# A change to a kernel

A Trainium2 kernel in raw Bass. Each change is traced through the code before it is run; then its result is given, and at the end why.

## The inputs

From the reference program:

~~~python
kernel_name = 'mk_conv_attn_hybrid_d2_conv_nhwc128_e7f0a8'
~~~

The reference program's inputs, by name, type and shape:

~~~text
x: float32 [4, 64, 64, 128]
L0_conv_w_qkv: float32 [128, 384]
L0_conv_w_out: float32 [128, 128]
L0_conv_b_out: float32 [128]
L1_attn_W_qkv: float32 [384, 128]
L1_attn_W_out: float32 [128, 128]
L1_attn_b_out: float32 [128]
L1_attn_gn_w: float32 [128]
L1_attn_gn_b: float32 [128]
L1_ffn_router_w: float32 [128, 8]
L1_ffn_router_b: float32 [8]
L1_ffn_expert_w: float32 [8, 128, 128]
L1_ffn_expert_b: float32 [8, 128]
~~~

## The kernel

This version passes the check below. Parts that the changes do not touch are left out, as marked.

~~~python
import numpy as np
import concourse.bass as bass
from concourse import mybir
from contextlib import ExitStack
F32 = mybir.dt.float32
F32R = mybir.dt.float32r
U32 = mybir.dt.uint32
I32 = mybir.dt.int32
ALU = mybir.AluOpType
ACT = mybir.ActivationFunctionType
X_AX = mybir.AxisListType.X
P = 128
B = 4
N = 64 * 64
C = 128
T = N // P
H = 4
D = C // H
CH = 512
NCH = N // CH
TPB = CH // P
# ... lines 22 to 24 left out
SCALE1 = D ** -0.5
# ... lines 26 to 31 left out
HEADS = (range(LEAD), range(LEAD, H))
PART = (slice(0, LEAD * CH), slice(LEAD * CH, H * CH))
# ... lines 34 to 55 left out
    if first:
        return [jt - LAG] if jt >= LAG else []
    if jt < LAG:
        return [jt - LAG]
    return [] if jt == LAG else [0] if jt == LAG + 1 else [1, 2] if jt == LAG + 2 else [jt - LAG]
def held_before(jt):
    return max(w for w in range(jt - 12, jt) if not aside(w % T) and slot(w % T) == slot(jt))
def adds_until(j):
    if j < 0:
        return adds_until(T + j) - ADDS
    return 2 if j in (0, 2) else 4 if j in (1, 3) else 2 * (3 + ADDED.index(j))
HALF = T // 2
HCH = NCH // 2
NDVE = EXPERTS // 2
EBUF = 3
# ... lines 71 to 77 stand in the diff
    out_v = out.rearrange("b y z c -> (b y z c)").rearrange("(b p n) -> b p n", b=B, p=P)
    ctx = ExitStack()
    with ctx:
        def sb(name, shape, dt=F32, stack=ctx):
            return stack.enter_context(nc.sbuf_tensor(name, shape, dt))
        def sem(name):
            return ctx.enter_context(nc.semaphore(name))
        def settle(engine):
            engine.sem_inc(s_settled, 1)
        X = sb("X", [P, T, C])
        XT = sb("XT", [P, N])
        Q = sb("Q", [P, N])
        K = sb("K", [P, N])
        V = sb("V", [P, T, C])
        KE = sb("KE", [P, 3 * N])
        EA = sb("EA", [P, 2, H * CH])
        RM = sb("RM", [P, H, CH])
        XN = sb("XN", [P, T, C])
# ... lines 96 to 101 stand in the diff
        DACC = RM[:, :, :].rearrange("p h n -> p (h n)")
        ZX = RM[:, :, :].rearrange("p (k t) n -> p k t n", k=2)
        WQKV = sb("WQKV", [P, 3 * C])
        WOUT0 = sb("WOUT0", [P, C])
        WR = sb("WR", [P, EXPERTS])
        RB = sb("RB", [P, EXPERTS])
        BO0 = sb("BO0", [P, C])
        BO1 = sb("BO1", [P, C])
        GNW = sb("GNW", [P, C])
        GNB = sb("GNB", [P, C])
        EB = sb("EB", [P, TPB, C])
        WEXP = sb("WEXP", [P, EXPERTS, C])
        WQKV1 = sb("WQKV1", [P, 3 * C])
        WOUT1 = sb("WOUT1", [P, C])
        CONST = sb("CONST", [P, 6 * P])
        IDENT = CONST[:, 0:P]
        GAVG = CONST[:, P:2 * P]
        ONES = CONST[:, 2 * P:3 * P]
        NEG = CONST[:, 3 * P:4 * P]
        BLOCK = CONST[:, 4 * P:5 * P]
        RANK = CONST[:, 5 * P:5 * P + EXPERTS]
        ST = sb("ST", [P, T, 6])
        MV = sb("MV", [P, 2])
# ... lines 125 to 130 left out
        SMALL = sb("SMALL", [P, 16])
        KSUM = sb("KSUM", [P, 2])
        SS = sb("SS", [P, 2, NCH])
        MXS = sb("MXS", [P, NCH])
        RT = sb("RT", [P, T])
        RU = sb("RU", [P, T])
        RA = sb("RA", [P, T])
        RY = sb("RY", [P, T])
        MEAN = sb("MEAN", [P, T])
        FLAG = sb("FLAG", [P, 2], I32)
        NIL = sb("NIL", [P, 2, 2])
        PVC = sb("PVC", [P, CH])
        REC = sb("REC", [P, CH])
        SMC = sb("SMC", [P, CH])
        Z2 = sb("Z2", [P, 2, 2 * C])
        NM = sb("NM", [P, T])
# ... lines 147 to 152 stand in the diff
        GB = sb("GB", [P, C])
        L = sb("L", [P, T, EXPERTS])
        OH = sb("OH", [P, T, EXPERTS])
        TK = sb("TK", [P, T, EXPERTS])
        GT = sb("GT", [P, T, EXPERTS])
        G32 = sb("G32", [P, T, 32])
        GTT = sb("GTT", [P, NCH, P])
        R1 = sb("R1", [P, 4, T])
        BK8 = ctx.enter_context(nc.psum_tensor("BK8", [P, 8, CH], F32))
        BK = [BK8[:, i, :] for i in range(8)]
        PV, SM = BK[6], BK[7]
        s_settled = sem("s_settled")
        s_cmean = sem("s_cmean")
        s_centred = sem("s_centred")
        s_const = sem("s_const")
# ... lines 168 to 174 left out
        s_pre = sem("s_pre")
        s_cst = sem("s_cst")
        s_gm = sem("s_gm")
        s_gn = sem("s_gn")
# ... lines 179 to 214 left out
        s_z_a = sem("s_z_a")
        s_zT = sem("s_zT")
        s_zc = sem("s_zc")
        s_k1 = sem("s_k1")
        s_k1c = sem("s_k1c")
        s_k1m = sem("s_k1m")
        s_k1x = sem("s_k1x")
        s_k1e = sem("s_k1e")
        s_v1 = sem("s_v1")
        s_v1c = sem("s_v1c")
        s_q1 = sem("s_q1")
        s_q1s = sem("s_q1s")
        s_q1e = sem("s_q1e")
        s_q1r = sem("s_q1r")
        s_q1n = sem("s_q1n")
# ... lines 230 to 239 stand in the diff
        s_route = sem("s_route")
        s_rt = sem("s_rt")
        s_rte = sem("s_rte")
        s_gate = sem("s_gate")
        s_gtT = sem("s_gtT")
        s_gtc = sem("s_gtc")
        s_ebm = sem("s_ebm")
        s_eba = sem("s_eba")
        s_ex = sem("s_ex")
        s_comb = sem("s_comb")
        s_zx = sem("s_zx")
        s_zs = sem("s_zs")
# ... lines 252 to 258 stand in the diff
        def nth_even(c):
# ... lines 260 to 266 stand in the diff
            return EA[:, jt // 4 % 2, PART[p]] if aside(jt) else E[:, slot(jt), PART[p]]
        def head_exps(jt, h):
            columns = slice(h * CH, (h + 1) * CH)
            return EA[:, jt // 4 % 2, columns] if aside(jt) else E[:, slot(jt), columns]
        def scored(tile, p):
            first = bank(tile, HEADS[p][0])
            return BK8[:, first:first + len(HEADS[p]), :]
        k_order = (*range(HCH, NCH), *range(HCH))
        q_order = (*range(1, NCH), 0)
        block = ctx.enter_context(nc.Block())
        @block.sync
        def _(sp):
            loads = [(WQKV[:, :], w_qkv0), (WOUT0[:, :], w_out0), (WR[:, :], router_w),
                     (RB[:, :], router_b.partition_broadcast(P)), (BO0[:, :], b_out0.partition_broadcast(P)),
                     (BO1[:, :], b_out1.partition_broadcast(P)), (GNW[:, :], gn_w.partition_broadcast(P)),
                     (GNB[:, :], gn_b.partition_broadcast(P)), (CONST[:, :], consts),
                     (WQKV1[:, :], w_qkvT), (WOUT1[:, :], w_outT),
# ... lines 284 to 287 left out
            for s in range(TPB):
                sp.dma_start(EB[32 * s:32 * s + EXPERTS, s, :], expert_b).then_inc(s_eb, 16)
            def load_x(b):
                for i in range(4):
                    part = slice(i * T // 4 * C, (i + 1) * T // 4 * C)
                    sp.dma_start(XN[:, :, :].rearrange("p t c -> p (t c)")[:, part], x_v[b, :, part]).then_inc(s_x_in[i], 16)
            def store(b):
                for i in range(4):
                    part = slice(i * T // 4 * C, (i + 1) * T // 4 * C)
# ... lines 297 to 308 left out
        def _(pool):
# ... lines 310 to 314 left out
            pool.wait_ge(s_eb, TPB * 16)
            for b in range(batches):
# ... lines 317 to 323 left out
                for i in range(4):
                    part = slice(i * T // 4, (i + 1) * T // 4)
# ... lines 326 to 378 left out
                for i, c in enumerate(q_order):
                    pool.wait_ge(s_q1r, b * NCH + i + 1)
                    q = QE[:, c * CH:(c + 1) * CH].rearrange("p (g d) -> p g d", d=D)
                    r = QSUM[:, c * TPB * H:(c + 1) * TPB * H].unsqueeze(2).to_broadcast([P, TPB * H, D])
                    nc.gpsimd.tensor_tensor(q, q, r, ALU.mult).then_inc(s_q1n, 1)
# ... lines 384 to 397 left out
        def _(act):
            act.sem_inc(s_pvc, 1)
            for b in range(batches):
                if b == 0:
                    act.wait_ge(s_gn, b + 1)
                    for c in range(1, NCH, 2):
                        act.wait_ge(s_xT, b * NCH + c)
                        nc.scalar.activation(XT[:, c * CH:(c + 1) * CH], BK[c], ACT.Identity,
                                             bias=SMALL[:, 13:14], scale=SMALL[:, 12:13]).then_inc(s_xn_act, 1)
                    for i, c in enumerate(pre_order):
# ... lines 408 to 410 left out
                for i, c in enumerate(pre_order):
# ... lines 412 to 419 left out
                    if c % 2:
                        nc.scalar.activation(Q[:, c * CH:(c + 1) * CH], BK[c], ACT.Copy).then_inc(s_qh, 1)
                for i, c in enumerate(pre_order):
                    act.wait_ge(s_proj, b * (3 * NCH) + 2 * NCH + i + 1)
                    nc.scalar.activation(V[:, c * TPB:(c + 1) * TPB, :].rearrange("p t c -> p (t c)"), BK[c],
                                         ACT.Copy).then_inc(s_v, 1)
                def copy_out(after):
                    act.wait_ge(s_pv, after * T + HEAD)
                    act.wait_ge(s_ot, after)
                    nc.scalar.activation(PVC[:, :], PV, ACT.Copy).then_inc(s_pvc, 1)
                def exponentials(c):
                    for s in range(STEPS):
# ... lines 432 to 434 left out
                        if s == 2 * LAG + 2 and c:
                            act.wait_ge(s_sum, b * NCH + c)
                            nc.scalar.activation(SMC[:, :], PV, ACT.Copy).then_inc(s_smc, 1)
# ... lines 438 to 451 left out
                def transposed(done, c):
                    act.wait_ge(s_zT, b * (2 * NCH) + done * NCH + c + 1)
                    nc.scalar.activation(XT[:, c * CH:(c + 1) * CH], BK[c], ACT.Copy).then_inc(s_zc, 1)
                def normed(half):
                    act.wait_ge(s_ln, b * 2 + half + 1)
                    chunks = range(half * HCH, (half + 1) * HCH)
                    for c in chunks[1::2]:
                        for t in range(c * TPB, (c + 1) * TPB):
                            last = nc.scalar.activation(Z[:, t * C:(t + 1) * C], X[:, t, :], ACT.Identity,
                                                        bias=NM[:, t:t + 1], scale=RY[:, t:t + 1])
                        last.then_inc(s_z_a, 1)
                    for c in chunks:
                        transposed(0, c)
                def keys(c):
# ... lines 466 to 472 stand in the diff
                    chunks = range(half * HCH, (half + 1) * HCH)
                    normed(half)
                    for c in chunks:
                        keys(c)
                    if half == 0:
                        for c in chunks:
                            values1(c)
                def q_exponentials(chunks):
                    for c in chunks:
# ... lines 482 to 491 stand in the diff
                    nc.scalar.activation(kh, kh, ACT.Exp, bias=SMALL[:, 8:9],
                                         accum_out=KSUM[:, half:half + 1]).then_inc(s_k1e, 1)
                q_exponentials([2])
                for i, c in enumerate(k_order):
                    act.wait_ge(s_kT, b * NCH + i + 1)
                    nc.scalar.activation(KT[:, c * CH:(c + 1) * CH], BK[1 + i % HCH], ACT.Copy).then_inc(s_kTc, 1)
                    if 3 + i < NCH:
# ... lines 499 to 505 stand in the diff
                    nc.scalar.activation(part, BK[c], ACT.Copy).then_inc(s_x1, 1)
                def ratios():
                    ratio = R1[:, 3, :]
                    act.wait_ge(s_rt, b + 1)
                    nc.scalar.activation(ratio, ratio, ACT.Exp).then_inc(s_rte, 1)
                for c in range(NCH):
                    transposed(1, c)
                following = b + 1 < batches
                if following:
                    act.wait_ge(s_gn, b + 2)
                    for i in range(NCH):
                        act.wait_ge(s_xT, (b + 1) * NCH + i + 1)
                        nc.scalar.activation(VT[:, i * CH:(i + 1) * CH], window_bank(i), ACT.Identity,
                                             bias=SMALL[:, 13:14], scale=SMALL[:, 12:13]).then_inc(s_xv, 1)
                    for i in range(NCH):
# ... lines 521 to 523 left out
                        nc.scalar.activation(K[:, i * CH:(i + 1) * CH], window_bank(NCH + i), ACT.Copy).then_inc(s_kev, 1)
# ... lines 525 to 527 left out
                for t in range(T):
# ... lines 529 to 531 left out
                    for e in range(NDVE, EXPERTS):
                        k = slice((e - NDVE) * C, (e - NDVE + 1) * C)
                        last = nc.scalar.activation(ZX[:, t // 2 % 2, t % 2, k], expert_bank(t, 1)[:, k], ACT.Copy,
                                                    scale=GT[:, t, e:e + 1])
                    last.then_inc(s_zx, 1)
                    if following and t % TPB == TPB - 1:
                        c = t // TPB
# ... lines 539 to 541 left out
        def _(dve):
            v = nc.vector
            def chain(done, before):
                n = [0]
                def link(instruction):
                    n[0] += 1
                    instruction.then_inc(done, 1)
                    dve.wait_ge(done, before + n[0])
                return link, n
# ... lines 551 to 558 left out
            def statistics(c):
                for t in range(c * TPB, (c + 1) * TPB):
                    last = v.bn_stats(ST[:, t, :], X[:, t, :])
                return last
            def deviations(mix_link, half):
                tiles = slice(half * HALF, (half + 1) * HALF)
                me, qe, mo, qo = (ST[:, tiles, i] for i in (1, 2, 4, 5))
                ra, rt, ru = RA[:, 0:HALF], RT[:, 0:HALF], RU[:, 0:HALF]
                v.tensor_tensor(ru, qe, qo, ALU.add)
                mix_link(v.tensor_tensor(ra, me, mo, ALU.subtract))
# ... lines 569 to 571 left out
                rsqrt(mix_link, RY[:, tiles], ra, HALF)
            def layernorm(mix_link, half, last):
                mix_link(last)
                tiles = slice(half * HALF, (half + 1) * HALF)
                me, qe, mo, qo = (ST[:, tiles, i] for i in (1, 2, 4, 5))
                mean, ra, rt, ru = MEAN[:, tiles], RA[:, 0:HALF], RT[:, 0:HALF], RU[:, 0:HALF]
                v.tensor_tensor(mean, me, mo, ALU.add)
                v.tensor_tensor(ru, qe, qo, ALU.add)
                mix_link(v.tensor_tensor(ra, me, mo, ALU.subtract))
# ... lines 581 to 584 left out
                rsqrt(mix_link, RY[:, tiles], ra, HALF)
                v.scalar_tensor_tensor(NM[:, tiles], mean, -1.0, RY[:, tiles], ALU.mult, ALU.mult).then_inc(s_ln, 1)
                for c in range(half * HCH, (half + 1) * HCH, 2):
                    for t in range(c * TPB, (c + 1) * TPB):
                        last = v.tensor_scalar(Z[:, t * C:(t + 1) * C], X[:, t, :], MEAN[:, t:t + 1], RY[:, t:t + 1],
                                               ALU.subtract, ALU.mult)
                    last.then_inc(s_z_d, 1)
            group_link, group_n = chain(s_group, 0)
            def group_statistics(g):
                return v.bn_stats(GST[:, g, :], XN[:, :, g * PER:(g + 1) * PER])
            def group_rows(last):
# ... lines 596 to 599 left out
                group_link(v.tensor_tensor(GD[:, :], me, mo, ALU.subtract))
# ... lines 601 to 622 left out
            for b in range(batches):
                def group_norm(nb):
                    dve.wait_ge(s_gm, nb * 3 + 2)
                    pre_link(v.tensor_scalar(RA[:, 0:1], group_bank(nb)[:, G + 1:G + 2], -1.0, 1e-5, ALU.mult, ALU.add))
                    rsqrt(pre_link, SMALL[:, 12:13], RA[:, 0:1], 1)
                    v.tensor_tensor(SMALL[:, 13:14], group_bank(nb)[:, G:G + 1], SMALL[:, 12:13],
                                    ALU.mult).then_inc(s_gn, 1)
                if b == 0:
                    pre_link, pre_n = chain(s_pre, 0)
# ... lines 632 to 637 left out
                    group_norm(0)
                    dve.wait_ge(s_gn, 1)
                    for c in pre_order[1::2]:
                        dve.wait_ge(s_xT, c or NCH)
                        v.tensor_scalar(XT[:, c * CH:(c + 1) * CH], BK[c], SMALL[:, 12:13], SMALL[:, 13:14],
                                        ALU.mult, ALU.add).then_inc(s_xn_dve, 1)
                def q_maximum(i):
                    c = pre_order[i]
                    dve.wait_ge(s_sq, b * NCH + i + 1)
                    return v.reduce_max(MXS[:, c:c + 1], SQ[:, 1, c * CH:(c + 1) * CH], X_AX)
                if b == 0:
                    for i, c in enumerate(pre_order):
# ... lines 650 to 653 left out
                for i, c in enumerate(pre_order):
# ... lines 655 to 659 left out
                pre_link(q_maximum(NCH - 1))
                v.reduce_max(RA[:, 2:3], MXS[:, :], X_AX)
                pre_link(v.reduce_sum(RA[:, 0:2], SS[:, :, :], X_AX))
                pre_link(v.tensor_scalar(RA[:, 0:3], RA[:, 0:3], 1e-24, None, ALU.max))
                rsqrt(pre_link, SMALL[:, 6:9], RA[:, 0:3], 3)
                v.tensor_tensor(SMALL[:, 9:10], SMALL[:, 6:7], SMALL[:, 7:8], ALU.mult)
                pre_link(v.tensor_tensor(SMALL[:, 10:11], SMALL[:, 7:8], SMALL[:, 8:9], ALU.mult))
                v.tensor_tensor(SMALL[:, 14:15], SMALL[:, 10:11], RA[:, 2:3], ALU.mult).then_inc(s_bound, 1)
                first, others = slice(0, CH), slice(CH, N)
                v.tensor_scalar(Q[:, first], Q[:, first], SMALL[:, 9:10], None, ALU.mult).then_inc(s_qs, 1)
                dve.wait_ge(s_gm, b * 3 + 3)
                pre_link(v.reduce_max(SMALL[0:1, 15:16], BK[0][0:1, 0:H], X_AX))
                limit = SCALE1 * safe_bound / SCALE0
                v.tensor_scalar(FLAG[0:1, 0:1], SMALL[0:1, 15:16], limit, None, ALU.is_gt)
                v.tensor_scalar(FLAG[0:1, 1:2], SMALL[0:1, 15:16], limit, 0.0, ALU.is_gt, ALU.is_equal).then_inc(s_flag, 1)
                dve.wait_ge(s_qh, b * (NCH // 2) + NCH // 2)
                v.tensor_scalar(Q[:, others], Q[:, others], SMALL[:, 9:10], None, ALU.mult).then_inc(s_qs, 1)
                dve.wait_ge(s_flag, b + 1)
                dve.wait_ge(s_bias, b * 4 + 1)
                assert pre_n[0] == PRE_LINKS, pre_n
# ... lines 680 to 703 left out
                def attend(c, safe):
# ... lines 705 to 730 left out
                    for i, jt in enumerate(ADDED):
# ... lines 732 to 768 left out
                mix_link, mix_n = chain(s_mix, b * MIX_LINKS)
                dve.wait_ge(s_bias, b * 4 + 4)
                def onto_x(ready, done, c):
                    dve.wait_ge(ready, b * NCH + c + 1)
                    part = X[:, c * TPB:(c + 1) * TPB, :].rearrange("p t c -> p (t c)")
# ... lines 774 to 788 left out
                def k_maxima(chunks):
                    for c in chunks:
                        dve.wait_ge(s_k1c, b * NCH + c + 1)
                        v.reduce_max(MXS[:, c:c + 1], K[:, c * CH:(c + 1) * CH], X_AX).then_inc(s_k1m, 1)
                def q_shifted(chunks):
                    for c in chunks:
                        g = slice(c * TPB * H, (c + 1) * TPB * H)
                        dve.wait_ge(s_q1, b * NCH + c + 1)
                        q = BK[c].rearrange("p (g d) -> p g d", d=D)
                        e = QE[:, c * CH:(c + 1) * CH].rearrange("p (g d) -> p g d", d=D)
                        mix_link(v.reduce_max(QM[:, g], q, X_AX))
                        v.tensor_tensor(e, q, QM[:, g].unsqueeze(2).to_broadcast([P, TPB * H, D]),
                                        ALU.subtract).then_inc(s_q1s, 1)
                def q_summed(places):
                    for c in q_order[places]:
                        g = slice(c * TPB * H, (c + 1) * TPB * H)
                        dve.wait_ge(s_q1e, b * NCH + c + 1)
                        mix_link(v.reduce_sum(QSUM[:, g], QE[:, c * CH:(c + 1) * CH].rearrange("p (g d) -> p g d", d=D), X_AX))
                        v.reciprocal(QSUM[:, g], QSUM[:, g]).then_inc(s_q1r, 1)
                k_maxima(range(HCH))
                q_shifted(range(HCH // 2))
                k_maxima(range(HCH, NCH))
                dve.wait_ge(s_k1m, b * NCH + NCH)
                mix_link(v.reduce_max(SMALL[:, 10:11], MXS[:, :], X_AX))
                v.tensor_scalar(SMALL[:, 8:9], SMALL[:, 10:11], -1.0, None, ALU.mult).then_inc(s_k1x, 1)
                q_shifted(range(HCH // 2, HCH))
# ... lines 815 to 850 stand in the diff
                mix_link(v.tensor_tensor(AT2[:, :], AT[:, :], GA[:, :], ALU.mult))
                v.scalar_tensor_tensor(AT2[:, :], GB[:, :], 1.0 / H, AT2[:, :], ALU.mult, ALU.add).then_inc(s_at, 1)
                def half_statistics(half):
                    for c in range(half * HCH, (half + 1) * HCH):
                        dve.wait_ge(s_x1, b * NCH + c + 1)
                        last = statistics(c)
                    mix_link(last)
                half_statistics(0)
                deviations(mix_link, 0)
                for c in range(HCH, NCH):
                    onto_x(s_y2, s_x1, c)
                def over(x2):
                    return x2.unsqueeze(2).to_broadcast([P, T, EXPERTS])
                rank = RANK.unsqueeze(1).to_broadcast([P, T, EXPERTS])
                first, other, top, ratio = (R1[:, i, :] for i in range(4))
                def logits(half):
                    tiles = slice(half * HALF, (half + 1) * HALF)
                    bank = BK[7 * half][:, 0:HALF * EXPERTS].rearrange("p (t e) -> p t e", e=EXPERTS)
                    dve.wait_ge(s_route, b * 2 + half + 1)
                    return v.tensor_tensor(L[:, tiles, :], bank,
                                           RY[:, tiles].unsqueeze(2).to_broadcast([P, HALF, EXPERTS]), ALU.mult)
                def one_hot(best, onehot):
                    mix_link(v.reduce_max(best, L[:, :, :], X_AX))
                    mix_link(v.tensor_tensor(onehot, L[:, :, :], over(best), ALU.is_equal))
                    mix_link(v.tensor_tensor(onehot, onehot, rank, ALU.mult))
                    mix_link(v.reduce_max(top, onehot, X_AX))
                    mix_link(v.tensor_tensor(onehot, rank, over(top), ALU.is_equal))
                def best_two():
# ... lines 879 to 883 left out
                    v.tensor_tensor(ratio, other, first, ALU.subtract).then_inc(s_rt, 1)
# ... lines 885 to 898 left out
                def combine(c):
                    part = X[:, c * TPB:(c + 1) * TPB, :].rearrange("p t c -> p (t c)")
# ... lines 901 to 903 left out
                    for t in range(c * TPB, (c + 1) * TPB):
# ... lines 905 to 922 left out
                assert mix_n[0] == MIX_LINKS, mix_n
        @block.tensor
        def _(pe):
            def mm(o, lhsT, rhs, start=True, stop=True, shared=False):
                return nc.tensor.matmul(o, lhsT, rhs, start=start, stop=stop, skip_group_check=shared)
            def transposes(dst, src, c):
                for t in range(c * TPB, (c + 1) * TPB):
                    last = nc.tensor.transpose(dst[:, (t % TPB) * P:(t % TPB + 1) * P], src(t), IDENT)
                return last
            def group_means(nb):
                pe.wait_ge(s_cst, nb * 2 + 1)
                mm(group_bank(nb)[:, 0:G], NEG, GM[:, :]).then_inc(s_gm, 1)
            def group_moments(nb):
                pe.wait_ge(s_cst, nb * 2 + 2)
                mm(group_bank(nb)[:, G:G + 1], GM4[:, :, :].rearrange("p g e -> p (g e)"), NEG[:, 0:1])
                mm(group_bank(nb)[:, G + 1:G + 2], GV4[:, :, :].rearrange("p g e -> p (g e)"), NEG[:, 0:1]).then_inc(s_gm, 1)
            pe.sem_inc(s_pv, HEAD)
            pe.wait_ge(s_const, 12 * 16)
            pe.wait_ge(s_eb, TPB * 16)
            for i in range(2):
                mm(BK[i], NEG, WEXP[:, i * NDVE:(i + 1) * NDVE, :].rearrange("p e c -> p (e c)"))
            mm(BK[2][:, 0:EXPERTS], NEG, WR[:, :]).then_inc(s_cmean, 1)
            pe.wait_ge(s_centred, 1)
            for b in range(batches):
# ... lines 947 to 950 left out
                if b == 0:
                    for c in pre_order:
                        if c == 1 or c and c % 2 == 0:
                            pe.wait_ge(s_x_in[c // 2], 16)
                        if c == 0:
                            group_means(0)
                            group_moments(0)
                            pe.wait_ge(s_gn, 1)
                        transposes(BK[c], lambda t: XN[:, t, :], c).then_inc(s_xT, 1)
                xt = VT if b else XT
                def projected(c, m):
                    mm(BK[c], WQKV[:, m * C:(m + 1) * C], xt[:, c * CH:(c + 1) * CH]).then_inc(s_proj, 1)
# ... lines 963 to 969 left out
                for i, c in enumerate(pre_order):
# ... lines 971 to 973 left out
                for i, c in enumerate(pre_order):
# ... lines 975 to 978 left out
                    if i == NCH - 2:
                        pe.wait_ge(s_bound, b + 1)
                        pe.wait_ge(s_copied, b * (NCH + NCH // 2) + NCH + NCH // 2)
                        mm(BK[0][0:1, 0:H], SMALL[:, 14:15], BLOCK[:, 0:P:D]).then_inc(s_gm, 1)
                    if c == 0:
                        pe.wait_ge(s_flag, b + 1)
                    for t in range(c * TPB, (c + 1) * TPB):
                        last = mm(BK[c][:, (t % TPB) * C:(t % TPB + 1) * C], xt[:, t * P:(t + 1) * P], WQKV[:, 2 * C:3 * C])
                    last.then_inc(s_proj, 1)
                def scores(tile, p, safe):
                    c, jt = tile // T, tile % T
                    for h in HEADS[p]:
                        rows = slice(D * h, D * h + D)
                        last = mm(BK[bank(tile, h)], K[rows, jt * P:(jt + 1) * P], Q[rows, c * CH:(c + 1) * CH], stop=safe)
                    if not safe:
                        for h in HEADS[p]:
                            last = mm(BK[bank(tile, h)], NEG, RM[:, h, :], start=False)
                    last.then_inc(s_scores, 1)
                def maxima(c):
                    for s in range(STEPS):
                        jt, p = s // 2, s % 2
                        pe.wait_ge(s_gmax, b * GEN + c * STEPS + (s + 1))
                        for h in HEADS[p]:
                            rows = slice(D * h, D * h + D)
                            last = mm(BK[bank(0, h)], K[rows, jt * P:(jt + 1) * P], Q[rows, c * CH:(c + 1) * CH])
                        last.then_inc(s_gscore, 1)
                    pe.wait_ge(s_gred, b * (NCH + 1) + c + 1)
                def values(jt):
                    for h in range(H):
                        last = mm(PV[D * h:D * h + D, :], V[:, jt, D * h:D * h + D], head_exps(jt, h),
                                  start=(jt == 0), stop=(jt == T - 1))
                    last.then_inc(s_pv, 1)
                def sums(after, par):
                    pe.wait_ge(s_merge, after * 2 + MERGE0)
                    pe.wait_ge(s_rec, after)
                    for h in range(H):
                        a = ACC[:, par, h * CH:(h + 1) * CH]
                        last = mm(PV[D * h:D * h + D, :], ONES[:, 0:D], a)
                    last.then_inc(s_sum, 1)
                def last_sums():
# ... lines 1019 to 1022 left out
                    for h in range(H):
                        mm(SM[D * h:D * h + D, :], ONES[:, 0:D], ACC[:, 1, h * CH:(h + 1) * CH], stop=False)
                    for h in range(H):
                        last = mm(SM[D * h:D * h + D, :], ONES[:, 0:D], DACC[:, h * CH:(h + 1) * CH], start=False)
# ... lines 1027 to 1057 left out
                def project(c):
                    for t in range(c * TPB, (c + 1) * TPB):
                        last = mm(BK[c][:, (t % TPB) * C:(t % TPB + 1) * C], Q[:, t * P:(t + 1) * P], WOUT0[:, :])
# ... lines 1061 to 1081 left out
                def residual(c):
                    part = X[:, c * TPB:(c + 1) * TPB, :].rearrange("p t c -> p (t c)")
                    mm(BK[c], IDENT, part, stop=False, shared=True)
                def transposed(c):
                    if c % 2:
                        pe.wait_ge(s_z_a, b * (NCH // 2) + c // 2 + 1)
                    else:
                        pe.wait_ge(s_z_d, b * (NCH // 2) + c // 2 + 1)
                    transposes(BK[c], lambda t: Z[:, t * C:(t + 1) * C], c).then_inc(s_zT, 1)
                def token_major(c, weights, signal):
                    for t in range(c * TPB, (c + 1) * TPB):
                        last = mm(BK[c][:, (t % TPB) * C:(t % TPB + 1) * C], XT[:, t * P:(t + 1) * P], weights)
                    last.then_inc(signal, 1)
                for half in range(2):
                    chunks = range(half * HCH, (half + 1) * HCH)
                    for c in chunks:
                        transposed(c)
                    for c in chunks:
                        pe.wait_ge(s_zc, b * (2 * NCH) + c + 1)
                        mm(BK[c], WQKV1[:, C:2 * C], XT[:, c * CH:(c + 1) * CH]).then_inc(s_k1, 1)
# ... lines 1102 to 1125 stand in the diff
                    if i < HCH:
                        pe.wait_ge(s_q1s, b * NCH + i + 2)
                    else:
                        pe.wait_ge(s_kTc, b * NCH + i - HCH + 1)
                    transposes(BK[1 + i % HCH], lambda t: K[:, t * P:(t + 1) * P], c).then_inc(s_kT, 1)
# ... lines 1131 to 1168 stand in the diff
                    last.then_inc(s_y2, 1)
                def turned(c):
                    pe.wait_ge(s_x1, b * NCH + c + 1)
                    transposes(BK[c], lambda t: X[:, t, :], c).then_inc(s_zT, 1)
                def route(c):
                    half = c // HCH
                    for t in range(c * TPB, (c + 1) * TPB):
                        i = t % HALF
                        last = mm(BK[7 * half][:, i * EXPERTS:(i + 1) * EXPERTS], XT[:, t * P:(t + 1) * P], WR[:, :])
                    if c % HCH == HCH - 1:
                        last.then_inc(s_route, 1)
                def expert(t, part):
                    return mm(expert_bank(t, part), XT[:, t * P:(t + 1) * P],
                              WEXP[:, part * NDVE:(part + 1) * NDVE, :].rearrange("p e c -> p (e c)"))
                for c in range(HCH):
                    second(c)
                for c in range(HCH):
                    turned(c)
                second(HCH)
                second(HCH + 1)
                pe.wait_ge(s_zc, b * (2 * NCH) + NCH + HCH)
                route(0)
                route(1)
                second(HCH + 2)
                route(2)
                second(HCH + 3)
                route(3)
                def first_experts():
                    for t in range(EBUF):
                        expert(t, 0)
                        expert(t, 1).then_inc(s_ex, 1)
                for c in range(HCH, NCH):
                    turned(c)
                pe.wait_ge(s_zc, b * (2 * NCH) + 2 * NCH)
                for c in range(HCH, NCH):
                    route(c)
                if following:
                    for i in range(NCH):
                        if i >= 6:
                            pe.wait_ge(s_xv, b * NCH + i - 5)
                        transposes(window_bank(i), lambda t: XN[:, t, :], i).then_inc(s_xT, 1)
                    for i in range(NCH):
# ... lines 1211 to 1213 left out
                        mm(window_bank(NCH + i), WQKV[:, C:2 * C], VT[:, i * CH:(i + 1) * CH]).then_inc(s_proj, 1)
                    pe.wait_ge(s_kev, b * NCH + NCH)
                first_experts()
                def gates(half):
                    pe.wait_ge(s_gate, b + 1)
                    for k in range(HCH):
                        a = HCH * half + k
                        last = nc.tensor.transpose(BK[7 * half][:, k * P:(k + 1) * P],
                                                   G32[:, TPB * a:TPB * (a + 1), :].rearrange("p t e -> p (t e)"), IDENT)
                    last.then_inc(s_gtT, 1)
                def biases(c):
# ... lines 1225 to 1228 left out
                    mm(BK[7 * (c // HCH)], GTT[:, c, :], EB[:, :, :].rearrange("p t c -> p (t c)")).then_inc(s_ebm, 1)
# ... lines 1230 to 1232 left out
                for t in range(EBUF, T):
                    if t % TPB == 0:
                        biases(t // TPB)
# ... lines 1236 to 1241 left out
def constants():
# ... lines 1243 to 1246 left out
    return np.concatenate([
        np.eye(P), (i[:, None] // per == i[None, :] // per) / per, np.ones((P, P)), np.full((P, P), -1.0 / P),
        (i[:, None] // D == i[None, :] // D) * SCALE1, rank], axis=1).astype(np.float32)
# ... lines 1250 to 1265 left out
~~~

## The check

Each version is built for the chip and then run in the instruction-level simulator with its race detector on. The run must end, and the outputs must be finite and agree with the reference within bounds. A version can fail by a data race, a semaphore race, a deadlock, NaN or inf, wrong values, a read of memory that it has not written, or a refusal by the build. The simulator fills memory that was never written with NaN and refuses most reads of bytes that still belong to an earlier tile.

## Change 1, to the kernel above

~~~diff
--- before.py
+++ after.py
@@ -71,7 +71,7 @@
 PRE_LINKS = 28
 GROUPS = (3, 4, 5, 6)
 PER = C // G
-MIX_LINKS = 115
+MIX_LINKS = 117
 def hybrid_kernel(nc, x, w_qkv0, w_out0, b_out0, w_qkvT, w_outT, b_out1, gn_w, gn_b, router_w, router_b,
                   expert_w, expert_b, consts, out, safe_bound=SAFE_BOUND, batches=B):
     x_v = x.rearrange("b y z c -> (b y z c)").rearrange("(b p n) -> b p n", b=B, p=P)
@@ -96,6 +96,7 @@
         E = KE[:, :].rearrange("p (r n) -> p r n", r=RING)
         SQ = KE[:, 0:2 * N].rearrange("p (m n) -> p m n", m=2)
         KT, QE, Z = KE[:, 0:N], KE[:, N:2 * N], KE[:, 2 * N:3 * N]
+        GS, MQ, MA, ATC, WV = (KE[:, 2 * N + i * C:2 * N + (i + 1) * C] for i in range(5))
         QT = EA[:, :, :].rearrange("p k n -> p (k n)")
         VT = V[:, :, :].rearrange("p t c -> p (t c)")
         ACC = XT[:, :].rearrange("p (g n) -> p g n", g=2)
@@ -147,6 +148,7 @@
         QM = sb("QM", [P, T * H])
         QSUM = sb("QSUM", [P, T * H])
         CTX = sb("CTX", [P, C])
+        KZ = sb("KZ", [P, C])
         AT = sb("AT", [P, C])
         AT2 = sb("AT2", [P, C])
         GA = sb("GA", [P, C])
@@ -230,10 +232,11 @@
         s_kT = sem("s_kT")
         s_kTc = sem("s_kTc")
         s_ctx = sem("s_ctx")
+        s_kz = sem("s_kz")
         s_at = sem("s_at")
         s_qT = sem("s_qT")
         s_qTc = sem("s_qTc")
-        s_y1 = sem("s_y1")
+        s_gram = sem("s_gram")
         s_y2 = sem("s_y2")
         s_bst = sem("s_bst")
         s_gst = sem("s_gst")
@@ -252,7 +255,7 @@
         COMB = T * NDVE
         PAIRS = T // 2 * 3
         def group_bank(b):
-            return BK[7] if b else BK[0]
+            return BK[6] if b else BK[0]
         def window_bank(i):
             return BK[1 + i % 6]
         pre_order = (*range(1, NCH), 0)
@@ -260,7 +263,9 @@
             return c // 2 if c else NCH // 2
         def nth_odd(c):
             return (c + 1) // 2
-        OPENED = 3
+        TURNS = 5
+        def turn_bank(i):
+            return BK[1 + i % TURNS]
         def expert_bank(t, part):
             return BK[1 + 2 * (t % EBUF) + part]
         def exps(jt, p):
@@ -466,7 +471,7 @@
                     act.wait_ge(s_k1, b * NCH + c + 1)
                     nc.scalar.activation(K[:, c * CH:(c + 1) * CH], BK[c], ACT.Copy).then_inc(s_k1c, 1)
                 def values1(c):
-                    act.wait_ge(s_v1, b * NCH + c + 1)
+                    act.wait_ge(s_v1, b * HCH + c + 1)
                     nc.scalar.activation(V[:, c * TPB:(c + 1) * TPB, :].rearrange("p t c -> p (t c)"), BK[c],
                                          ACT.Copy).then_inc(s_v1c, 1)
                 for half in range(2):
@@ -482,10 +487,7 @@
                         act.wait_ge(s_q1s, b * NCH + c + 1)
                         nc.scalar.activation(QE[:, c * CH:(c + 1) * CH], QE[:, c * CH:(c + 1) * CH],
                                              ACT.Exp).then_inc(s_q1e, 1)
-                for c in range(HCH, NCH):
-                    values1(c)
-                    if c < HCH + 2:
-                        q_exponentials([c - HCH])
+                q_exponentials([0, 1])
                 act.wait_ge(s_k1x, b + 1)
                 for half in (1, 0):
                     kh = K[:, half * HALF * P:(half + 1) * HALF * P]
@@ -499,7 +501,7 @@
                         q_exponentials([3 + i])
                 for i, c in enumerate(q_order):
                     act.wait_ge(s_qT, b * NCH + i + 1)
-                    nc.scalar.activation(QT[:, c * CH:(c + 1) * CH], BK[c], ACT.Copy).then_inc(s_qTc, 1)
+                    nc.scalar.activation(QT[:, c * CH:(c + 1) * CH], turn_bank(i), ACT.Copy).then_inc(s_qTc, 1)
                 for c in range(HCH):
                     act.wait_ge(s_y2, b * NCH + c + 1)
                     part = X[:, c * TPB:(c + 1) * TPB, :].rearrange("p t c -> p (t c)")
@@ -815,36 +817,43 @@
                 q_summed(slice(0, 1))
                 q_shifted(range(HCH, NCH))
                 q_summed(slice(1, HCH))
+                dve.wait_ge(s_ctx, b * 3 + 1)
+                v.tensor_copy(KZ[:, :], BK[0][:, 0:C]).then_inc(s_kz, 1)
                 dve.wait_ge(s_k1e, b * 2 + 2)
                 mix_link(v.tensor_tensor(SMALL[:, 9:10], KSUM[:, 0:1], KSUM[:, 1:2], ALU.add))
                 mix_link(v.reciprocal(SMALL[:, 11:12], SMALL[:, 9:10]))
-                dve.wait_ge(s_ctx, b * 2 + 1)
-                v.scalar_tensor_tensor(CTX[:, :], BK[0][:, 0:C], SMALL[:, 11:12], BLOCK,
+                dve.wait_ge(s_ctx, b * 3 + 2)
+                v.scalar_tensor_tensor(CTX[:, :], BK[5][:, 0:C], SMALL[:, 11:12], BLOCK,
                                        ALU.mult, ALU.mult).then_inc(s_at, 1)
                 following = b + 1 < batches
                 if following:
                     group_spread(b + 1)
                 q_summed(slice(HCH, NCH))
-                dve.wait_ge(s_ctx, b * 2 + 2)
+                dve.wait_ge(s_ctx, b * 3 + 3)
                 v.scalar_tensor_tensor(AT[:, :], BO1[:, :], 1.0 / H, BK[0][:, C:2 * C],
                                        ALU.mult, ALU.add).then_inc(s_at, 1)
                 if following:
                     pre_link, pre_n = chain(s_pre, (b + 1) * PRE_LINKS)
                     group_norm(b + 1)
                 mix_link(v.memset(G32[:, :, :], 0.0))
-                for i, c in enumerate(q_order):
-                    dve.wait_ge(s_y1, b * NCH + i + 1)
-                    last = v.bn_stats(ST[:, c, :], BK[c])
-                mix_link(last)
+                dve.wait_ge(s_gram, b + 1)
+                mix_link(v.tensor_copy(GS, BK[7][:, 0:C]))
+                mix_link(v.reduce_sum(SMALL[:, 1:2], GS, X_AX))
+                v.tensor_scalar(MQ, BLOCK, SMALL[:, 1:2], 1.0 / (SCALE1 * H * N), ALU.mult, ALU.mult)
+                v.tensor_scalar(MA, ONES, SMALL[:, 1:2], 1.0 / (H * N), ALU.mult, ALU.mult).then_inc(s_bst, 1)
+                dve.wait_ge(s_gst, b * 3 + 1)
+                v.tensor_tensor(ATC, AT[:, :], BK[0][:, 2 * C:3 * C], ALU.subtract).then_inc(s_bst, 1)
+                mix_link(v.bn_stats(ST[:, 0, :], BK[0][:, 3 * C:4 * C]))
                 settle(dve)
-                v.bn_aggr(MV[:, :], ST[:, 0:NCH, :].rearrange("p a s -> p (a s)")).then_inc(s_bst, 1)
-                dve.wait_ge(s_gst, b * 2 + 1)
-                mix_link(v.tensor_copy(SMALL[:, 0:1], BK[7][:, 0:1]))
-                mix_link(v.tensor_tensor(SMALL[:, 1:2], MV[:, 0:1], SMALL[:, 0:1], ALU.add))
-                v.scalar_tensor_tensor(SMALL[:, 2:3], SMALL[:, 1:2], SMALL[:, 1:2], MV[:, 1:2],
-                                       ALU.mult, ALU.add).then_inc(s_bst, 1)
-                dve.wait_ge(s_gst, b * 2 + 2)
-                mix_link(v.tensor_scalar(RA[:, 0:1], BK[7][:, 1:2], -1.0, 1e-5, ALU.mult, ALU.add))
+                v.bn_aggr(MV[:, :], ST[:, 0, :]).then_inc(s_bst, 1)
+                dve.wait_ge(s_bst, b * 4 + 3)
+                v.tensor_scalar(SMALL[:, 0:1], MV[:, 0:1], -1.0, None, ALU.mult)
+                dve.wait_ge(s_gst, b * 3 + 2)
+                mix_link(v.tensor_tensor(WV, ATC, BK[7][:, C:2 * C], ALU.mult))
+                v.reduce_sum(SMALL[:, 2:3], WV, X_AX).then_inc(s_bst, 1)
+                dve.wait_ge(s_gst, b * 3 + 3)
+                mix_link(v.tensor_scalar(RA[:, 0:1], BK[7][:, 0:1], -1.0 / N, 1e-5, ALU.mult, ALU.add))
+                mix_link(v.tensor_tensor(RA[:, 0:1], RA[:, 0:1], MV[:, 1:2], ALU.add))
                 rsqrt(mix_link, SMALL[:, 3:4], RA[:, 0:1], 1)
                 mix_link(v.tensor_scalar(GA[:, :], GNW[:, :], SMALL[:, 3:4], None, ALU.mult))
                 v.scalar_tensor_tensor(GB[:, :], GA[:, :], SMALL[:, 0:1], GNB[:, :], ALU.mult, ALU.add)
@@ -1102,24 +1111,30 @@
                     if half == 0:
                         pe.wait_ge(s_ot, b * NCH + NCH + 1)
                         project(7)
-                    for c in chunks:
-                        pe.wait_ge(s_k1c, b * NCH + c + 1)
-                        token_major(c, WQKV1[:, 2 * C:3 * C], s_v1)
                     if half == 0:
                         for c in chunks:
-                            pe.wait_ge(s_v1c, b * NCH + c + 1)
+                            pe.wait_ge(s_k1c, b * NCH + c + 1)
+                            token_major(c, WQKV1[:, 2 * C:3 * C], s_v1)
+                        for c in chunks:
+                            pe.wait_ge(s_v1c, b * HCH + c + 1)
                             token_major(c, WQKV1[:, 0:C], s_q1)
                 for c in range(HCH, NCH):
-                    pe.wait_ge(s_v1c, b * NCH + c + 1)
+                    pe.wait_ge(s_k1c, b * NCH + c + 1)
                     token_major(c, WQKV1[:, 0:C], s_q1)
                 following = b + 1 < batches
                 def context(i):
                     pe.wait_ge(s_kTc, b * NCH + i + 1)
                     c = k_order[i]
+                    if i == HCH:
+                        pe.wait_ge(s_q1s, b * NCH + 6)
                     for t in range(c * TPB, (c + 1) * TPB):
-                        last = mm(BK[0][:, 0:C], KT[:, t * P:(t + 1) * P], V[:, t, :],
-                                  start=(t == k_order[0] * TPB), stop=(t == (k_order[-1] + 1) * TPB - 1))
-                    return last
+                        k = KT[:, t * P:(t + 1) * P]
+                        if c >= HCH:
+                            last = mm(BK[0][:, 0:C], Z[:, t * C:(t + 1) * C], k, start=(t == HALF), stop=(t == T - 1))
+                        else:
+                            last = mm(BK[5][:, 0:C], k, V[:, t, :], start=(t == 0), stop=False)
+                    if i == HCH - 1:
+                        last.then_inc(s_ctx, 1)
                 for i, c in enumerate(k_order):
                     if i % HCH == 0:
                         pe.wait_ge(s_k1e, b * 2 + i // HCH + 1)
@@ -1131,38 +1146,59 @@
                     if i >= HCH - 1:
                         context(i - HCH + 1)
                 for i in range(HCH + 1, NCH):
-                    last = context(i)
-                last.then_inc(s_ctx, 1)
+                    context(i)
+                pe.wait_ge(s_kz, b + 1)
+                mm(BK[5][:, 0:C], KZ[:, :], WQKV1[:, 2 * C:3 * C], start=False).then_inc(s_ctx, 1)
                 if following:
                     pe.wait_ge(s_q1s, b * NCH + NCH)
                     group_means(b + 1)
-                for i, c in enumerate(q_order):
+                def gram(i):
+                    pe.wait_ge(s_q1n, b * NCH + i + 1)
+                    c = q_order[i]
+                    for t in range(c * TPB, (c + 1) * TPB):
+                        last = mm(BK[7][:, 0:C], QE[:, t * P:(t + 1) * P], QE[:, t * P:(t + 1) * P],
+                                  start=(t == q_order[0] * TPB), stop=(t == (q_order[-1] + 1) * TPB - 1))
+                    return last
+                def turn(i):
+                    if i >= TURNS:
+                        pe.wait_ge(s_qTc, b * NCH + i - TURNS + 1)
+                    transposes(turn_bank(i), lambda t: QE[:, t * P:(t + 1) * P], q_order[i]).then_inc(s_qT, 1)
+                pe.wait_ge(s_q1s, b * NCH + NCH)
+                for i in range(NCH):
                     if i == 4:
                         pe.wait_ge(s_at, b * 3 + 1)
                         mm(BK[0][:, C:2 * C], CTX[:, :], WOUT1[:, :]).then_inc(s_ctx, 1)
                         if following:
                             group_moments(b + 1)
-                    if c == 0:
-                        pe.wait_ge(s_at, b * 3 + 2)
-                    pe.wait_ge(s_q1n, b * NCH + i + 1)
-                    if c == 7 and following:
-                        pe.wait_ge(s_gn, b + 2)
-                    transposes(BK[c], lambda t: QE[:, t * P:(t + 1) * P], c).then_inc(s_qT, 1)
-                for i, c in enumerate(q_order):
-                    pe.wait_ge(s_qTc, b * NCH + i + 1)
-                    for t in range(c * TPB, (c + 1) * TPB):
-                        last = mm(BK[c][:, (t % TPB) * C:(t % TPB + 1) * C], QT[:, t * P:(t + 1) * P], AT[:, :])
-                    last.then_inc(s_y1, 1)
-                pe.wait_ge(s_bst, b * 2 + 1)
-                mm(BK[7][:, 0:1], NEG, MV[:, 0:1]).then_inc(s_gst, 1)
-                pe.wait_ge(s_bst, b * 2 + 2)
-                mm(BK[7][:, 1:2], NEG, SMALL[:, 2:3]).then_inc(s_gst, 1)
-                for c in range(OPENED):
-                    residual(c)
+                    last = gram(i)
+                    if i == NCH - 1:
+                        last.then_inc(s_gram, 1)
+                turn(0)
+                turn(1)
+                pe.wait_ge(s_at, b * 3 + 2)
+                pe.wait_ge(s_bst, b * 4 + 1)
+                mm(BK[0][:, 2 * C:3 * C], MQ, AT[:, :])
+                mm(BK[0][:, 3 * C:4 * C], MA, AT[:, :]).then_inc(s_gst, 1)
+                turn(2)
+                turn(3)
+                pe.wait_ge(s_bst, b * 4 + 2)
+                mm(BK[7][:, C:2 * C], GS, ATC).then_inc(s_gst, 1)
+                turn(4)
+                turn(5)
+                pe.wait_ge(s_bst, b * 4 + 4)
+                mm(BK[7][:, 0:1], NEG, SMALL[:, 2:3]).then_inc(s_gst, 1)
+                turn(6)
+                turn(7)
+                pe.wait_ge(s_qTc, b * NCH + 3)
+                residual(3)
+                pe.wait_ge(s_qTc, b * NCH + 7)
+                residual(1)
+                pe.wait_ge(s_qTc, b * NCH + NCH)
+                residual(2)
+                pe.wait_ge(s_bst, b * 4 + 3)
+                residual(0)
                 pe.wait_ge(s_at, b * 3 + 3)
                 def second(c):
-                    if OPENED <= c < HCH:
-                        residual(c)
                     for t in range(c * TPB, (c + 1) * TPB):
                         last = mm(BK[c][:, (t % TPB) * C:(t % TPB + 1) * C], QT[:, t * P:(t + 1) * P], AT2[:, :],
                                   start=(c >= HCH), shared=(c < HCH))
~~~

### Trace

1. Hunks in order.
- MIX_LINKS 115 to 117.
- GS, MQ, MA, ATC, WV: five C-wide views of KE columns 2N to 2N+640, inside Z.
- KZ: new SBUF [P, C], 512 bytes per partition.
- s_kz is added, and s_y1 becomes s_gram.
- group_bank for b>0 moves from BK[7] to BK[6].
- OPENED gives way to TURNS = 5 and turn_bank(i) = BK[1 + i % 5].
- values1 counts with b * HCH; the half-1 values1 calls are dropped.
- ACT copies QT from turn_bank(i).
- DVE: KZ copy, CTX from BK[5], s_ctx three per batch, Gram-based statistics, s_bst four and s_gst three per batch.
- PE: half-1 V projection removed; context split over BK[0] and BK[5].
- PE: gram, turn and statistics matmuls; residuals in the order 3, 1, 2, 0.

2. Link count. Four go: `mix_link(last)`, the SMALL[0:1] copy, the SMALL[1:2] add and the old RA. Six come: GS, reduce_sum, bn_stats, WV and two on RA. 115 - 4 + 6 = 117, so the assert holds.

3. V in half 0 only. ACT's values1 runs for c = 0..3, so s_v1 and s_v1c rise by 4 per batch. For b=1 the waits are 5..8, matching `b * HCH + c + 1`. Half-1 q matmuls overwrite BK[4..7], last read by keys(c); `pe.wait_ge(s_k1c, b * NCH + c + 1)` covers that read. V tiles 16..31 lose their only printed reader, because context for c >= 4 reads Z instead.

4. Split context. k_order is 4,5,6,7,0,1,2,3. BK[0] starts at t = 16 and stops at t = 31, giving Z^T K. BK[5] starts at t = 0 and takes KZ^T Wv with start=False. The sum is K^T V, so the algebra holds. Could BK[5] still hold q chunk 5? `if i == HCH: pe.wait_ge(s_q1s, b * NCH + 6)` answers no. KZ is written by DVE after s_ctx 3b+1, and PE waits `s_kz, b + 1` before reading it.

5. Can DVE block ahead of the KZ copy? PE reaches context(3) at loop trip i = 6. That needs s_kTc and s_q1s, and DVE has issued every q_shifted by then. ACT's q_exponentials themselves wait only for s_q1s, and those that DVE needs here stand behind s_k1x and the s_kT waits 1 and 2, which need nothing that DVE issues after the KZ copy. No cycle appears.

6. Scratch inside Z. GS to WV cover Z tiles 0..4; context reads Z tiles 16..31. Tiles 0..4 were last read by PE transposes before gram, and DVE writes GS only after `dve.wait_ge(s_gram, b + 1)`. PE matmuls complete in program order, as the Trainium skill's TensorE page on matmul and the clock gate states, so those earlier reads are finished.

7. Statistics. Row sums of the Gram matrix are H times the token sums, since each head of q sums to 1. MQ and MA therefore carry means. ATC is AT less its per-head mean, and ATC·(G ATC) summed gives the within-channel squares. Multiplying the NEG product by -1/N yields division by N*128, and MV[1] adds the variance of channel means. The constants agree. Each VectorE operation has at most one PSUM tensor input.

8. Statistics ordering.
- BK[0] columns 2C:4C are written after s_at 3b+2 and s_bst 4b+1. They are reused by residual(0) only after s_bst 4b+3, which follows bn_stats.
- BK[7] columns C:2C are written after s_bst 4b+2, so the GS read has ended.
- BK[7] column 0 is written after s_bst 4b+4, so the WV read has ended.
- The four DVE increments occur in the order MA, ATC, bn_aggr, reduce_sum, as PE counts them.

9. BK[6] for the next batch's group statistics. PE waits s_q1s 8 before group_means. No turn uses bank 6, because 1 + i % 5 stops at 5. Its next visible writer is second(6), after s_at 3b+3, which DVE signals later than group_norm. That replaces the removed s_gn wait.

10. Gram. q_order is 1..7,0, so start is at t = 4 and stop at t = 3 in the last trip. The i == 4 insertions go to BK[0] and BK[6], leaving the BK[7] group undisturbed. `pe.wait_ge(s_q1s, b * NCH + NCH)` frees BK[7] from q_shifted(7).

11. Turns by hand: i = 0..7 use banks 1,2,3,4,5,1,2,3. turn(5) waits s_qTc 1, turn(6) waits 2 and turn(7) waits 3; each covers the copy of the bank's earlier occupant. turn(4) takes BK[5] after s_at 3b+1, when the CTX read is done. These reuses close.

12. Do the residuals wait for the last occupants?
- residual(1): BK[1] last held turn(5), whose copy makes s_qTc 8b+6. The wait is 8b+7, sufficient.
- residual(2): BK[2] last held turn(6), copy count 8b+7. The wait is 8b+8, sufficient.
- residual(3): BK[3] last held turn(7), because 1 + 7 % 5 = 3, copy count 8b+8. The wait is `pe.wait_ge(s_qTc, b * NCH + 3)`, which covers only turn(2).

13. Does anything else hold residual(3) back? PE issues turn(7), which increments s_qT to 8b+8. The s_qTc >= 8b+3 wait already passed before turn(7). Next comes `mm(BK[c], IDENT, part, stop=False, shared=True)` with c = 3, writing all 512 columns of BK[3]. ACT, at i = 7, waits s_qT 8b+8 and reads turn_bank(7) = BK[3] into QT chunk 0. No semaphore goes from that read to residual(3); the 8b+7 and 8b+8 waits come after it in PE's stream. X is not involved in the ordering, and residual's body is printed in full.

14. Consequence. A TensorE write and a ScalarE read meet in one bank with nothing between them. The Trainium skill's PSUM page says the hardware does not arbitrate this: a collision is raised and the reader can receive wrong data. QT chunk 0 could take residual data instead of transposed q. This occurs already in batch 0.

15. Ranking. The unordered pair on BK[3] is present on every schedule. Wrong values in QT would follow from it, but the race detector should report the access first. No deadlock, unwritten read or build refusal was found in the printed lines. The forecast is a data race between residual(3) on PE and ACT's last QT copy.

Verdict before the run: it fails with a data race (chance of passing: 4 in 100).

### Result

The version failed with a data race.

~~~text
PsumBankConflict: PSUM bank conflict (core 0): Activation READ(BK8) and the earlier PE WRITE(BK8) both use PSUM bank 3, partitions 0-31, and nothing orders them: the earlier instruction is PE instruction #2429 and engine Activation is only synchronized with PE instructions through #2428.
Prior Instruction I-42784 :  PE Matmult wait:S[s_qTc]>=3 out=[dt.float32@BK8_set+1536:[[4096, 128], [1, 512]]] in=[dt.float32@X_set+1536:[[4096, 128], [1, 512]], dt.float32@CONST_set:[[768, 128], [1, 128]]] start_tensor_calc=True stop_tensor_calc=False tile_size=(128, 128) tile_position=(0, 0) 
Current Instruction I-7004 : ACT Activation wait:S[s_qT]>=8 out=[dt.float32@EA_set:[[4096, 128], [1, 512]]] in=[dt.float32@BK8_set+1536:[[4096, 128], [1, 512]], 0, 1, 0] func=ActivationFunctionType.Copy  update:S[s_qTc]++1
~~~

## Trying a fix

Steps 12 to 14 found this fault. The PE write of the message is `residual(3)`, waiting only for s_qTc >= 3; the Activation read is the copy of `turn(7)`, waiting for s_qT >= 8. A repair must put `residual(3)` behind s_qTc 8b+8, which `residual(2)` already awaits.

~~~diff
--- before.py
+++ after.py
@@ -1190,10 +1190,9 @@
                 turn(6)
                 turn(7)
-                pe.wait_ge(s_qTc, b * NCH + 3)
-                residual(3)
                 pe.wait_ge(s_qTc, b * NCH + 7)
                 residual(1)
                 pe.wait_ge(s_qTc, b * NCH + NCH)
                 residual(2)
+                residual(3)
                 pe.wait_ge(s_bst, b * 4 + 3)
                 residual(0)
~~~

With s_qTc at 8b+8, all eight copies have ended, so bank 3 is free when `residual(3)` writes it. ACT needs only s_qT for those copies, and `turn(7)` precedes the wait, so no cycle arises. No count or space changes, and all four residuals still precede `second`. The remaining risk is a fault in the new statistics or in left-out lines that this first conflict hid; the printed orderings of banks 0, 5, 6 and 7 appear closed. Chance of passing: 88 in 100.

The patched version passed the check.

The patched version passes, which bears out the count 8b+8 for bank 3; it was not run on a chip. The patch cures the fault, since the write now follows the last copy, and adds no more order than that. Changing `NCH + 3` to `NCH + NCH` in place would also order it, but would hold `residual(1)` until 8b+8.

## Why change 1 failed

The deciding rule, that two engines' accesses to one bank and quadrant must be ordered, is in the message and in the Trainium skill's PSUM page. An overlap would harm a chip run; no chip run of this version is shown.

Before the change, each s_y1 matmul group waited for its chunk's QT copy, and every residual came after all of those groups in PE's stream. The removal of those groups took that protection away.

The trace in hindsight. The forecast was right, and steps 12 and 13 decided it.

Step 5 is false in "DVE has issued every q_shifted by then". At context(3) the printed waits guarantee six of eight: s_kTc 4 follows q_exponentials([5]), which waits s_q1s 6. Its finding of no cycle does not need the stronger claim.

Step 3 overstates in "their only printed reader": the printed `values(jt)`, and the VT view used when b > 0, also read V tiles 16..31. What loses its reader is the second layer's V in those tiles, which context alone read.

The first run stopped at the conflict and left steps 6 to 10, on statistics and BK[6], open. The patched version kept those lines and passed, so the check found no fault in them.

To carry over. When a rotation of PSUM banks is shortened so that banks are used twice, recompute for each later writer the count of the bank's last occupant's copy, not its first; here bank 3 needed 8 and waited for 3.
